# A change to a kernel

A Trainium2 kernel in raw Bass. Each change is traced through the code before it is run; then its result is given, and at the end why.

## The inputs

The reference program's inputs, by name, type and shape:

~~~text
x: float32 [2, 512, 144]
cond_1152: float32 [2, 144]
L0_cond_W_qkv: float32 [144, 432]
L0_cond_b_qkv: float32 [432]
L0_cond_W_proj: float32 [144, 144]
L0_cond_b_proj: float32 [144]
L0_cond_W_fc1: float32 [144, 576]
L0_cond_b_fc1: float32 [576]
L0_cond_W_fc2: float32 [576, 144]
L0_cond_b_fc2: float32 [144]
L0_cond_W_ada: float32 [144, 864]
L0_cond_b_ada: float32 [864]
L1_cond_Wq: float32 [144, 144]
L1_cond_Wk: float32 [144, 144]
L1_cond_Wv: float32 [144, 144]
L1_cond_Wp: float32 [144, 144]
L1_cond_bp: float32 [144]
L1_cond_W1: float32 [144, 576]
L1_cond_b1: float32 [576]
L1_cond_W2: float32 [576, 144]
L1_cond_b2: float32 [144]
L1_cond_Wa: float32 [144, 864]
L1_cond_ba: float32 [864]
~~~

## The kernel

This version passes the check below. Parts that the changes do not touch are left out, as marked.

~~~python
import concourse.bass as bass
import concourse.mybir as mybir
from contextlib import ExitStack
F32 = mybir.dt.float32
F32R = mybir.dt.float32r
BF16 = mybir.dt.bfloat16
U32 = mybir.dt.uint32
ALU = mybir.AluOpType
ACT = mybir.ActivationFunctionType
AX = mybir.AxisListType
P = 128
B, T, C = 2, 512, 144
L = 2
H = 16
D = C // H
FF = 4 * C
NT = T // P
R = C - P
NG = 4
HG = H // NG
# ... lines 21 to 28 left out
SCALE = float(D) ** -0.5
# ... lines 30 to 32 left out
Q_RUNS = [(0, 1, 3), (1, 1, 2), (2, 1, 1)]
K_RUNS = [(0, 3, 1), (0, 2, 1), (0, 1, 1)]
PRODUCTS = 6
MROW = PRODUCTS * D
# ... lines 37 to 49 stand in the diff
        if c >= 1 and c - 1 < NF:
            items.append(("tanh", l, b, c - 1))
# ... lines 52 to 62 stand in the diff
    return (qt + 1) * P if l else T
def first_query(l, kt):
    return kt * P if l else 0
def steps():
# ... lines 67 to 93 stand in the diff
            add("side", "DVE", item, 1500, *([("DVE", (*last, i)) for i in range(2)] if l or k else []))
            add("side", "POOL", item, 960, ("DVE", item))
        elif kind == "norm":
            after = [("POOL", ("stats", *item[1:]))]
            if norm:
                after += [("PE", ("hT", *norm[1:], r)) for r in range(2)]
            norm = item
            add("side", "DVE", item, 1060, *after)
        elif kind == "hT":
            k, r = rest[1:]
            add("side", "PE", item, 250 if r else 850, ("DVE", ("norm", l, b, k)))
# ... lines 105 to 123 stand in the diff
        elif kind == "tanh" and l == 0:
            add("side", "ACT", item, 520, ("DVE", ("fc1", *item[1:])))
        elif kind == "gate":
            add("side", "DVE", item, 620, ("ACT", ("fc1" if l else "tanh", *item[1:])))
    for g in range(GROUPS):
# ... lines 129 to 135 stand in the diff
        add("shift", "PE", ("mT", g), 250, ("POOL", ("msplit", g)))
        add("shift", "ACT", ("mT", g), 480, ("PE", ("mT", g)))
        add("rows", "POOL", ("mT", g), 1000, ("ACT", ("mT", g)))
        for u in range(HG * NT):
            kt = u // HG
            w = T - first_query(l, kt)
            n = g * NT + kt
            add("attend", "PE", ("scores", g, u), w / 2.4 + 60 * l, ("rows", ("mT", g)))
            add("attend", "ACT", ("scores", g, u), w / 1.2 + 60, ("PE", ("scores", g, u)),
                *([("PE", ("pv", (n - 2) // NT, (n - 2) % NT))] if n >= 2 else []))
            if u % HG == HG - 1:
                add("gather", "PE", ("pv", g, kt), w * 1.7 + 140, ("ACT", ("scores", g, u)),
                    *([("ACT", ("oT", g - 1))] if g and kt == 0 else []))
        add("gather", "ACT", ("oT", g), 480, ("PE", ("pv", g, NT - 1)), *([("PE", ("o", g - 1))] if g else []))
        add("gather", "PE", ("o", g), 450, ("ACT", ("oT", g)))
# ... lines 151 to 162 stand in the diff
    at = {q: 0 for q in queues}
    free = {engine: 0 for engine in PREFER}
    done, order = {}, {engine: [] for engine in PREFER}
    bank, before, holder = {}, {}, [(None, None)] * BANKS
    while any(at[q] < len(items) for q, items in queues.items()):
        best = None
        for engine, streams in PREFER.items():
            for rank, stream in enumerate(streams):
                q = (engine, stream)
# ... lines 172 to 181 stand in the diff
                    holds = [s == stream and i is not None and (t is None or t > start)
                             for (i, s), t in zip(holder, left)]
                    group = stream if stream in HOLD else "other"
                    others = [s not in HOLD and i is not None and (t is None or t > start)
                              for (i, s), t in zip(holder, left)]
                    calm = at["PE", "max"] == 0 or at["PE", "attend"] == len(queues["PE", "attend"])
                    used = sum(others) if group == "other" else sum(holds)
                    if used >= HOLD.get(group, 5 if calm else 2):
                        mine = [t for h, t in zip(others if group == "other" else holds, left) if h and t is not None]
# ... lines 191 to 202 left out
        start, _, engine, stream, item, k = best
        at[engine, stream] += 1
        free[engine] = done[engine, item] = start + cost[engine, item]
# ... lines 206 to 212 left out
ORDER, BANK, BEFORE = plan()
def ordinals(kinds):
    return {item: n for n, item in enumerate((item for item in SIDE if item[0] in kinds), 1)}
def two_block_kernel(nc, a, out):
    ctx = ExitStack()
    def sb(name, shape, dt=F32):
        return ctx.enter_context(nc.sbuf_tensor(name, shape, dt))
    def ps(name, shape):
        return ctx.enter_context(nc.psum_tensor(name, shape, F32))
    def sem(name):
        return ctx.enter_context(nc.semaphore(name))
    with ctx:
        ident = sb("ident", [P, P])
# ... lines 226 to 228 left out
        onesb = sb("onesb", [P, T], BF16)
        zerosb = sb("zerosb", [P, T], BF16)
        w_qk = [[sb(f"w_qk{l}{i}", [P, QK], F32R) for i in range(2)] for l in range(L)]
        w_v = [sb(f"w_v{l}", [P, C]) for l in range(L)]
        w_qkv_s = [sb(f"w_qkv_s{l}", [SR, 3 * C], F32R) for l in range(L)]
        w_fc1 = [[sb(f"w_fc1{l}{i}", [P, FF], F32R) for i in range(2)] for l in range(L)]
        w_fc1_s = [sb(f"w_fc1_s{l}", [SR, FF], F32R) for l in range(L)]
        w_proj = [sb(f"w_proj{l}", [P, C]) for l in range(L)]
        w_proj_r = [sb(f"w_proj_r{l}", [R + 1, C]) for l in range(L)]
        w_fc2 = [sb(f"w_fc2{l}", [P, NF, C]) for l in range(L)]
        g_proj = [[sb(f"g_proj{l}{b}", [P, C]) for b in range(B)] for l in range(L)]
        g_proj_r = [[sb(f"g_proj_r{l}{b}", [SR, C]) for b in range(B)] for l in range(L)]
# ... lines 241 to 248 stand in the diff
        stat = sb("stat", [P, NT, 6])
        mean = sb("mean", [P, NT, 2])
        veps = sb("veps", [P, NT])
        rstd = sb("rstd", [P, NT])
        half = sb("half", [P, NT])
        hn = sb("hn", [P, NT, C])
        hT = sb("hT", [P, T])
        hT_p = [sb(f"hT_p{i}", [P, T], F32R) for i in range(2)]
        hT_r = sb("hT_r", [R, T])
        hT_s = sb("hT_s", [SR, T], F32R)
        parts = sb("parts", [P, 3, 3, T], BF16)
        rest = sb("rest", [P, T])
        QS = [sb(f"QS{b}", [P, H, T], BF16) for b in range(B)]
        KS = [sb(f"KS{b}", [P, H, T], BF16) for b in range(B)]
# ... lines 263 to 272 left out
        aT = sb("aT", [P, T])
# ... lines 274 to 278 left out
        w_ada = [flat_xh[:, l * 6 * C:(l + 1) * 6 * C] for l in range(L)]
        w_ada_r = [flat_U[0:R + 1, l * 6 * C:(l + 1) * 6 * C] for l in range(L)]
# ... lines 281 to 283 left out
        raw_r = [[(aT[0:R + 1, 0:3 * C], OT[0:R + 1, 0:3 * C])[l],
                  g_fc2[1][l][0:R + 1, :, :].rearrange("p c n -> p (c n)")[:, 0:FF]] for l in range(L)]
        PB = [ps(f"PB{k}", [P, T]) for k in range(BANKS)]
        OB = ps("OB", [P, T])
        def bank_of(item):
# ... lines 289 to 295 stand in the diff
        fc1_in = [sem(f"fc1_in{l}") for l in range(L)]
        rows_zero = sem("rows_zero")
        filled_first = sem("filled_first")
        filled = sem("filled")
        q_zeroed = [sem(f"q_zeroed{b}") for b in range(B)]
        k_zeroed = [sem(f"k_zeroed{b}") for b in range(B)]
        filled_late = sem("filled_late")
        consts = sem("consts")
        pool_step = sem("pool_step")
        dve_step = sem("dve_step")
        th_ready = sem("th_ready")
# ... lines 307 to 313 stand in the diff
        outputs_filled = sem("outputs_filled")
        stats_ready = sem("stats_ready")
        rstd_ready = sem("rstd_ready")
        normed = sem("normed")
        bank_full = [sem(f"bank_full{k}") for k in range(BANKS)]
        bank_free = [sem(f"bank_free{k}") for k in range(BANKS)]
        high_ready = sem("high_ready")
# ... lines 321 to 327 stand in the diff
        o_ready = sem("o_ready")
        u_ready = sem("u_ready")
        t_ready = sem("t_ready")
# ... lines 331 to 333 left out
        for k in range(BANKS):
            for n, i in enumerate((i for i in ORDER["PE"] if BANK.get(i) == k), 1):
# ... lines 336 to 338 left out
        QKN = ordinals(("qk",))
        GATE = ordinals(("gate",))
        HTN = ordinals(("hT",))
        GELU_U = {i: n for n, i in enumerate((i for i in SIDE if i[0] == "fc1" and i[1] == 0), 1)}
        NSTACK = len(Q_RUNS) + len(K_RUNS)
        def full(eng, item):
            eng.wait_ge(bank_full[BANK[item]], nth[item])
        def released(eng, item):
            eng.wait_ge(bank_free[BANK[item]], nth[item])
        def attended(eng, g, kt):
            eng.wait_ge(pv_done, g * NT + kt + 1)
# ... lines 350 to 376 left out
        def _(sp):
            sp.dma_start(cond[:, 0, :], a["cond_1152"][0:P]).then_inc(cond_in, 16)
            sp.dma_start(cond_r[0:R, 0, :], a["cond_1152"][P:C]).then_inc(cond_in, 16)
# ... lines 380 to 395 stand in the diff
            sp.dma_start(raw_r[0][0][R:R + 1], row(a["L0_cond_b_qkv"])).then_inc(qkv_in[0], 16)
            sp.dma_start(w_v[0][:, :], w[0:P, QK:3 * C]).then_inc(qkv_in[0], 16)
            load_ada(0, 1)
            load_x(1)
            sp.wait_ge(filled, 1)
# ... lines 401 to 403 left out
            def load_fc1(l):
                w1, b1 = (a[n] for n in names[l][2:4])
                sp.dma_start(raw[l][1], w1[0:P, :]).then_inc(fc1_in[l], 16)
                sp.dma_start(raw_r[l][1][0:R], w1[P:C, :]).then_inc(fc1_in[l], 16)
                sp.dma_start(raw_r[l][1][R:R + 1], row(b1)).then_inc(fc1_in[l], 16)
            def load_out(l):
                wp, bp, _, _, w2, b2 = (a[n] for n in names[l])
                sp.dma_start(w_proj[l][:, :], wp[0:P, :]).then_inc(proj_in[l], 16)
                sp.dma_start(w_proj_r[l][0:R], wp[P:C, :]).then_inc(proj_in[l], 16)
                sp.dma_start(w_proj_r[l][R:R + 1], row(bp)).then_inc(proj_in[l], 16)
                sp.dma_start(w_fc2[l][:, 0:4, :], w2[0:4 * P, :].rearrange("(c p) n -> p c n", p=P)).then_inc(proj_in[l], 16)
                sp.dma_start(w_fc2[l][0:FW[4], 4, :], w2[4 * P:FF, :]).then_inc(proj_in[l], 16)
                sp.dma_start(w_fc2[l][FW[4]:FW[4] + 1, 4, :], row(b2)).then_inc(proj_in[l], 16)
            def load_rest(part):
                if part == 0:
                    load_fc1(0)
                    for i, name in enumerate(("L1_cond_Wq", "L1_cond_Wk")):
# ... lines 421 to 432 stand in the diff
                kind, *args = item
# ... lines 434 to 478 stand in the diff
            chain = [0]
            def link(ins):
# ... lines 481 to 487 stand in the diff
            link(nc.gpsimd.memset(mask_kq[:, :], 0.0))
            nc.gpsimd.affine_select(out=ident[:, :], in_=ident[:, :], compare_op=ALU.not_equal, fill=1.0,
                                    base=0, pattern=[[-1, P]], channel_multiplier=1)
            nc.gpsimd.affine_select(out=identb[:, :], in_=identb[:, :], compare_op=ALU.not_equal, fill=1.0,
                                    base=0, pattern=[[-1, P]], channel_multiplier=1)
            nc.gpsimd.memset(half[:, :], -0.5).then_inc(consts, 1)
            nc.gpsimd.affine_select(out=mask_qk[:, :], in_=mask_qk[:, :], compare_op=ALU.is_ge, fill=NEG,
                                    base=0, pattern=[[-1, P]], channel_multiplier=1)
            nc.gpsimd.affine_select(out=mask_kq[:, :], in_=mask_kq[:, :], compare_op=ALU.is_ge, fill=NEG,
                                    base=0, pattern=[[1, P]], channel_multiplier=-1).then_inc(consts, 1)
            nc.gpsimd.memset(raw_r[1][0], 0.0)
            nc.gpsimd.memset(w_qkv_s[1][:, :].bitcast(F32), 0.0)
            for l in range(L):
# ... lines 501 to 506 stand in the diff
                pool.wait_ge(gw_filled, 1)
                g = gates[l][b]
                nc.gpsimd.tensor_tensor(g_proj[l][b][:, :], w_proj[l][:, :], g[:, 0, :], ALU.mult)
                nc.gpsimd.tensor_tensor(g_proj_r[l][b][0:R + 1, :], w_proj_r[l][:, :], g[0:R + 1, 0, :], ALU.mult)
# ... lines 511 to 514 left out
            for item in ORDER["POOL"]:
                kind, *args = item
                if kind == "stats":
                    l, b, k = args
                    pool.wait_ge(stats_ready, STATS[item])
                    if STATS[item] == 1:
# ... lines 521 to 528 stand in the diff
                        link(ins)
                        for i in range(L):
                            for j in range(B):
# ... lines 532 to 535 left out
                elif kind == "wsplit":
                    l, k = args
                    pool.wait_ge(high_w, 2 * l + k + 1)
                    low_values(nc.gpsimd, l, k, link).then_inc(low_w[2 * l + k], 1)
                    pool.wait_ge(low_w[2 * l + k], 1)
# ... lines 541 to 553 left out
                elif kind == "mT":
                    g, = args
                    l, b, h = lb(g)
                    released(pool, item)
# ... lines 558 to 572 stand in the diff
                    l, k = args
                    act.wait_ge(fc1_in[l] if k else qkv_in[l], 48 if k else (96 if l else 64))
                    act.wait_ge(filled if l or k else filled_first, 1)
                    for whole, high, low in pieces(l, k):
                        nc.scalar.activation(high, whole, ACT.Copy)
                    r, s = raw_r[l][k], (w_qkv_s, w_fc1_s)[k][l]
                    if k:
                        ins = nc.scalar.activation(s[32:32 + R + 1, :], r, ACT.Copy)
# ... lines 581 to 585 left out
                elif kind == "hT":
# ... lines 587 to 589 left out
                    m = (mod_r if r else mod)[l]
                    dst, n = (hT_r, R) if r else (hT, P)
                    nc.scalar.activation(dst[:, :], bank_of(item)[0:n, :], ACT.Identity, scale=m[:, k, SC, b:b + 1],
                                         bias=m[:, k, SH, b:b + 1]).then_inc(bank_free[BANK[item]], 1)
                elif kind == "qk":
                    l, b, c = args
                    full(act, item)
                    if QKN[item] > 3:
# ... lines 598 to 605 stand in the diff
                    if g >= 2:
                        act.wait_ge(m_in[g % 2], 16 * (g // 2))
                    nc.scalar.activation(mT[:, g % 2, :], bank_of(item).bitcast(BF16)[0:3 * HG, 0:T],
                                         ACT.Copy).then_inc(bank_free[BANK[item]], 1)
                elif kind == "scores":
                    g, u = args
                    kt, j = divmod(u, HG)
                    full(act, item)
# ... lines 614 to 616 left out
                    nc.scalar.activation(probs[:, kt % 2, j, q0:T], bank_of(item)[:, q0:T],
                                         ACT.Exp, scale=SCALE).then_inc(bank_free[BANK[item]], 1)
                elif kind == "oT":
# ... lines 620 to 623 left out
                    if g == 0:
                        act.wait_ge(low_w[2], 1)
                    nc.scalar.activation(OT[:, :], OB[:, :], ACT.Copy).then_inc(o_ready, 1)
                elif kind == "aT":
                    l, b, r = args
                    full(act, item)
                    if (l, b, r) == (0, 0, 1):
                        act.wait_ge(outputs_filled, 1)
                    dst, n = (aT_r[0:R, :], R) if r else (aT[:, :], P)
                    nc.scalar.activation(dst, bank_of(item)[0:n, :], ACT.Copy).then_inc(bank_free[BANK[item]], 1)
                elif kind == "fc1":
                    l, b, c = args
                    full(act, item)
# ... lines 637 to 642 stand in the diff
                                         scale=0.5).then_inc(bank_free[BANK[item]], 1)
                elif kind == "tanh":
# ... lines 645 to 649 left out
        def _(dve):
# ... lines 651 to 658 left out
            nc.vector.tensor_scalar(cond[:, 1, :], cond[:, 0, :], 0.5, None, ALU.mult)
            nc.vector.tensor_scalar(cond_r[0:R, 1, :], cond_r[0:R, 0, :], 0.5, None, ALU.mult).then_inc(silu_ready, 1)
# ... lines 661 to 663 left out
            dve.wait_ge(th_ready, 1)
            dve.wait_ge(silu_ready, 1)
# ... lines 666 to 671 stand in the diff
            nc.vector.memset(aT_r[:, :], 1.0).then_inc(outputs_filled, 1)
            last_norm = None
            for item in ORDER["DVE"]:
                kind, *args = item
                bank = bank_of(item) if item in BANK else None
# ... lines 677 to 699 stand in the diff
                    nc.vector.tensor_copy(gates[l][b][:, :, :], bank[:, 0:2 * C].rearrange("p (k c) -> p k c", k=2)
                                          ).then_inc(bank_free[BANK[item]], 1)
                elif kind == "stats":
# ... lines 703 to 715 left out
                elif kind == "norm":
                    l, b, k = args
                    dve.wait_ge(rstd_ready, STATS[("stats", l, b, k)])
                    dve.wait_ge(stats_ready, STATS[("stats", l, b, k)])
# ... lines 720 to 727 left out
                elif kind == "hT":
                    l, b, k, r = args
                    released(dve, item)
                    if r:
                        nc.vector.tensor_copy(hT_s[64:64 + R, :], hT_r[:, :])
                        link(nc.vector.tensor_copy(hT_s[0:R, :], hT_r[:, :]))
                        nc.vector.tensor_tensor(hT_s[32:32 + R, :], hT_r[:, :], hT_s[0:R, :].bitcast(F32),
                                                ALU.subtract).then_inc(split, 1)
                    else:
                        link(nc.vector.tensor_copy(hT_p[0][:, :], hT[:, :]))
                        nc.vector.tensor_tensor(hT_p[1][:, :], hT[:, :], hT_p[0][:, :].bitcast(F32),
                                                ALU.subtract).then_inc(split, 1)
                elif kind == "qk":
                    l, b, c = args
                    w = QKW[c]
                    dve.wait_ge(high_ready, QKN[item])
                    if QKN[item] > 1:
                        dve.wait_ge(parts_ready, QKN[item] - 1)
                    hi, mid, lo = (parts[0:w, c, i, :] for i in range(3))
                    nc.vector.tensor_tensor(rest[0:w, :], bank[0:w, :], hi, ALU.subtract).then_inc(bank_free[BANK[item]], 1)
                    released(dve, item)
                    link(nc.vector.tensor_copy(mid, rest[0:w, :]))
                    nc.vector.tensor_tensor(lo, rest[0:w, :], mid, ALU.subtract).then_inc(parts_ready, 1)
                elif kind == "v":
# ... lines 752 to 755 left out
                    nc.vector.tensor_copy(V[b][:, 2 * i:2 * i + 2, :, 0:D],
                                          bank[:, 0:2 * C].rearrange("p (t h d) -> p t h d", t=2, h=H)
                                          ).then_inc(bank_free[BANK[item]], 1)
                elif kind == "max":
# ... lines 760 to 764 left out
                    nc.vector.tensor_reduce(negm[:, g % 2, qt, j:j + 1], bank[:, 0:keys_of(g // (B * NG), qt)],
                                            AX.X, ALU.max, negate=True).then_inc(bank_free[BANK[item]], 1)
                elif kind == "o":
# ... lines 768 to 770 left out
                    if l == 0 and g % NG == 0:
                        for i in ((1,) if b else (0, 2)):
                            dve.wait_ge(low_w[i], 1)
# ... lines 774 to 777 left out
                    nc.vector.tensor_tensor(at[b][:, :, h * D:(h + HG) * D].rearrange("p t (j d) -> p t j d", j=HG),
                                            o[:, :, :, 0:D], rden[:, :, :, None].to_broadcast([P, NT, HG, D]),
                                            ALU.mult).then_inc(bank_free[BANK[item]], 1)
                elif kind in ("proj", "fc2"):
# ... lines 782 to 785 left out
                    ins.then_inc(bank_free[BANK[item]], 1)
# ... lines 787 to 802 left out
        def _(pe):
            pe.wait_ge(consts, 2)
            def wide_product(bank, w, w_s, c0, n):
                cols = slice(c0, c0 + n)
                nc.tensor.matmul(bank[0:n, :], w[0][:, cols], hT_p[0][:, :], start=True, stop=False)
                nc.tensor.matmul(bank[0:n, :], w[0][:, cols], hT_p[1][:, :], start=False, stop=False)
                nc.tensor.matmul(bank[0:n, :], w[1][:, cols], hT_p[0][:, :], start=False, stop=False)
                return nc.tensor.matmul(bank[0:n, :], w_s[:, cols], hT_s[:, :], start=False, stop=True)
            for item in ORDER["PE"]:
                kind, *args = item
                if item in BEFORE:
# ... lines 814 to 844 stand in the diff
                    pe.wait_ge(normed, NORM[("norm", l, b, k)])
                    for t in range(NT):
                        src = hn[:, t, P:C] if r else hn[:, t, 0:P]
                        n = R if r else P
                        ins = nc.tensor.transpose(bank[0:n, t * P:(t + 1) * P], src, ident[:, :])
# ... lines 850 to 856 stand in the diff
                    l, b, i = args
                    for t in range(2):
                        tok = slice((2 * i + t) * P, (2 * i + t + 1) * P)
                        o = bank[:, t * C:(t + 1) * C]
                        nc.tensor.matmul(o, hT[:, tok], w_v[l][:, :], start=True, stop=False)
                        ins = nc.tensor.matmul(o, hT_s[:, tok], w_qkv_s[l][:, QK:3 * C], start=False, stop=True)
                    ins.then_inc(filled_bank, 1)
                elif kind == "max":
# ... lines 865 to 877 stand in the diff
                    ins = nc.tensor.matmul(o[:, 0:w], q, KS[b][0:KROWS, h + j, 0:w], start=True, stop=(l == 0))
                    if l:
                        ins = nc.tensor.matmul(o[:, w - P:w], identb[:, :], mask_qk[:, :], start=False, stop=True)
                    ins.then_inc(filled_bank, 1)
                elif kind == "mT":
                    g, = args
                    pe.wait_ge(msplit_ready, g + 1)
                    for t in range(NT):
                        ins = nc.tensor.transpose(bank.bitcast(BF16)[0:3 * HG, t * P:(t + 1) * P],
                                                  msp[:, t, :, :].rearrange("p s j -> p (s j)"), identb[:, :])
                    ins.then_inc(filled_bank, 1)
                elif kind == "scores":
# ... lines 890 to 899 left out
                    ins.then_inc(filled_bank, 1)
# ... lines 901 to 916 left out
                elif kind == "o":
# ... lines 918 to 921 left out
                    ins.then_inc(filled_bank, 1)
                elif kind == "aT":
                    l, b, r = args
                    released(pe, ("o", (l * B + b + 1) * NG - 1))
                    for t in range(NT):
                        src = at[b][:, t, P:C] if r else at[b][:, t, 0:P]
                        n = R if r else P
                        ins = nc.tensor.transpose(bank[0:n, t * P:(t + 1) * P], src, ident[:, :])
                    ins.then_inc(filled_bank, 1)
                elif kind == "proj":
                    l, b, i = args
                    pe.wait_ge(gated, l * B + b + 1)
                    for r in range(2):
                        released(pe, ("aT", l, b, r))
                    for t in range(2):
                        tok = slice((2 * i + t) * P, (2 * i + t + 1) * P)
                        o = bank[:, t * C:(t + 1) * C]
                        nc.tensor.matmul(o, aT[:, tok], g_proj[l][b][:, :], start=True, stop=False)
                        ins = nc.tensor.matmul(o, aT_r[:, tok], g_proj_r[l][b][:, :], start=False, stop=True)
# ... lines 941 to 947 stand in the diff
                    l, b, i = args
                    pe.wait_ge(g_ready, GATE[("gate", l, b, NF - 1)])
                    pe.wait_ge(filled_late, 1)
                    for t in range(2):
                        tok = slice((2 * i + t) * P, (2 * i + t + 1) * P)
                        for c in range(NF):
                            w = SR if c == NF - 1 else P
                            ins = nc.tensor.matmul(bank[:, t * C:(t + 1) * C], U[0:w, c, tok], g_fc2[l][b][0:w, c, :],
                                                   start=(c == 0), stop=(c == NF - 1))
                    ins.then_inc(filled_bank, 1)
# ... lines 958 to 971 left out
~~~

## The check

Each version is built for the chip and then run in the instruction-level simulator with its race detector on. The run must end, and the outputs must be finite and agree with the reference within bounds. A version can fail by a data race, a semaphore race, a deadlock, NaN or inf, wrong values, a read of memory that it has not written, or a refusal by the build. The simulator fills memory that was never written with NaN and refuses most reads of bytes that still belong to an earlier tile.

## Change 1, to the kernel above

~~~diff
--- before.py
+++ after.py
@@ -37,13 +37,11 @@
 KROWS = 96
 SH, SC, GA = 0, 1, 2
 def head_items(l, b):
-    return ([("stats", l, b, 0), ("norm", l, b, 0), ("hT", l, b, 0, 0), ("hT", l, b, 0, 1)]
-            + [("qk", l, b, c) for c in range(3)] + [("v", l, b, i) for i in range(2)])
-def ada_items(l, k):
-    return [("arow", l, k), ("acol", l, k)]
+    return ([("stats", l, b, 0), ("norm", l, b, 0), ("hT", l, b, 0, 1), ("hT", l, b, 0, 0)]
+            + [("qk", l, b, c) for c in (2, 0, 1)] + [("v", l, b, i) for i in range(2)])
 def tail_items(l, b):
     items = [("aT", l, b, 0), ("aT", l, b, 1), ("proj", l, b, 0), ("proj", l, b, 1),
-             ("stats", l, b, 1), ("norm", l, b, 1), ("hT", l, b, 1, 0), ("hT", l, b, 1, 1)]
+             ("stats", l, b, 1), ("norm", l, b, 1), ("hT", l, b, 1, 1), ("hT", l, b, 1, 0)]
     for c in range(NF + 2):
         if c < NF:
             items.append(("fc1", l, b, c))
@@ -52,11 +50,11 @@
         if c >= 2:
             items.append(("gate", l, b, c - 2))
     return items + [("fc2", l, b, 0), ("fc2", l, b, 1)]
-SIDE = ([("wsplit", 0, 0)] + ada_items(0, 0) + head_items(0, 0) + ada_items(0, 1)
-        + [("agate", 0, b) for b in range(B)] + [("wsplit", 0, 1), ("wsplit", 1, 0), ("wsplit", 1, 1)]
-        + head_items(0, 1) + ada_items(1, 0) + ada_items(1, 1) + [("agate", 1, b) for b in range(B)]
+SIDE = ([("acol", 0, 0), ("wsplit", 0, 0)] + head_items(0, 0) + head_items(0, 1)
         + tail_items(0, 0) + head_items(1, 0) + tail_items(0, 1) + head_items(1, 1)
         + tail_items(1, 0) + tail_items(1, 1))
+WEIGHTS = ([("acol", 0, 1), ("wsplit", 0, 1), ("wsplit", 1, 0), ("wsplit", 1, 1), ("acol", 1, 0), ("acol", 1, 1)]
+           + [("agate", l, b) for l in range(L) for b in range(B)])
 GROUPS = L * B * NG
 BANKS = 7
 def keys_of(l, qt):
@@ -67,27 +65,32 @@
     out = []
     def add(stream, engine, item, ns, *after):
         out.append((stream, engine, item, ns, after))
-    cost = {"arow": (1900, 520), "acol": (600, 350), "agate": (600, 370), "v": (1000, 370),
-            "proj": (1150, 370), "fc2": (2900, 370)}
+    cost = {"acol": (800, 350), "agate": (1150, 370), "v": (1000, 370), "proj": (1150, 370), "fc2": (2900, 370)}
+    loaded = {("acol", 0, 0): 5500, ("acol", 0, 1): 10000, ("wsplit", 0, 0): 7500, ("wsplit", 0, 1): 12000,
+              ("wsplit", 1, 0): 14000, ("wsplit", 1, 1): 16000, ("acol", 1, 0): 18000, ("agate", 0, 0): 9000,
+              ("agate", 1, 0): 18000}
     norm = None
-    for item in SIDE:
+    for item in SIDE + WEIGHTS:
         kind, l, *rest = item
         b = rest[0]
+        stream = "side" if item in SIDE else "weights"
         if kind in cost:
-            after = {"arow": [], "acol": [("DVE", ("arow", l, b))],
-                     "agate": [("DVE", ("arow", l, 0)), ("DVE", ("arow", l, 1))],
-                     "v": [("DVE", ("hT", l, b, 0, 1))],
-                     "proj": [("ACT", ("aT", l, b, 0)), ("ACT", ("aT", l, b, 1))],
+            after = {"acol": [], "agate": [],
+                     "v": [("DVE", ("hT", l, b, 0, 0))],
+                     "proj": [("ACT", ("aT", l, b, 0)), ("ACT", ("aT", l, b, 1)), ("POOL", ("agate", l, b))],
                      "fc2": [("DVE", ("gate", l, b, NF - 1))]}[kind]
-            add("side", "PE", item, cost[kind][0], *after)
-            add("side", "DVE", item, cost[kind][1], ("PE", item))
+            add(stream, "PE", item, cost[kind][0], *after, loaded.get(item, 0))
+            add(stream, "DVE", item, cost[kind][1], ("PE", item))
             if kind == "agate":
-                add("side", "POOL", item, 3200, ("DVE", item))
+                add(stream, "POOL", item, 3200, ("DVE", item), 50000)
             if kind == "fc2" and l == L - 1:
                 add("side", "SP", item, 500, ("DVE", item))
         elif kind == "wsplit":
-            add("side", "ACT", item, 1600)
-            add("side", "POOL" if rest + [l] != [0, 0] else "DVE", item, 3500 if rest + [l] != [0, 0] else 1100, ("ACT", item))
+            add(stream, "ACT", item, 1700, loaded[item])
+            if stream == "side":
+                add(stream, "DVE", item, 1100, ("ACT", item))
+            else:
+                add(stream, "POOL", item, 6500 if b else 3500, ("ACT", item), 25000)
         elif kind == "stats":
             k = rest[1]
             last = ("proj", l, b) if k else ("fc2", l - 1, b)
@@ -105,19 +108,19 @@
             add("side", "ACT", item, 660, ("PE", item), ("DVE", ("acol", l, k)))
             add("side", "DVE", item, 1350 if r else 1050, ("ACT", item))
         elif kind == "qk":
-            add("side", "PE", item, 860, ("DVE", ("hT", l, b, 0, 1)))
+            add("side", "PE", item, 860, ("DVE", ("hT", l, b, 0, 0)), ("POOL", ("wsplit", l, 0)) if l else ("DVE", ("wsplit", 0, 0)))
             add("side", "ACT", item, 480, ("PE", item))
             add("side", "DVE", item, 1700, ("ACT", item))
             c = rest[1]
-            after = [("PE", ("scores", (b + 1) * NG - 1, 15))] if l and c == 2 else []
-            add("side", "SP", item, 500 if c < 2 else 6500, ("DVE", item), *after)
+            after = [("PE", ("scores", (b + 1) * NG - 1, 15))] if l and c < 2 else []
+            add("side", "SP", item, (4500, 6000, 900)[c], ("DVE", item), *after)
         elif kind == "aT":
             add("side", "PE", item, 250 if rest[1] else 450, ("DVE", ("o", (l * B + b + 1) * NG - 1)))
             add("side", "ACT", item, 480, ("PE", item))
         elif kind == "fc1":
             c = rest[1]
-            mlp = [("DVE", ("gate", *((l, 0) if b else (l - 1, 1)), c))] if l or b else []
-            add("side", "PE", item, 860, ("DVE", ("hT", l, b, 1, 1)))
+            mlp = [("DVE", ("gate", *((l, 0) if b else (l - 1, 1)), c))] if l or b else [("POOL", ("wsplit", 1, 1)), ("PE", ("agate", 1, B - 1))]
+            add("side", "PE", item, 860, ("DVE", ("hT", l, b, 1, 0)), ("POOL", ("wsplit", l, 1)))
             add("side", "ACT", item, 960, ("PE", item), *mlp)
             if l == 0:
                 add("side", "DVE", item, 1000, ("ACT", item))
@@ -129,7 +132,7 @@
         l, b = g // (B * NG), g // NG % B
         for u in range(HG * NT):
             w = keys_of(l, u % NT)
-            add("max", "PE", ("max", g, u), w / 2.4 + 60 * l, ("SP", ("qk", l, b, 2)))
+            add("max", "PE", ("max", g, u), w / 2.4 + 60 * l, ("SP", ("qk", l, b, 1)))
             add("max", "DVE", ("max", g, u), w / 0.96 + 65, ("PE", ("max", g, u)),
                 *([("POOL", ("msplit", g - 2))] if g >= 2 else []))
         add("shift", "POOL", ("msplit", g), 900, ("DVE", ("max", g, 15)), *([("PE", ("mT", g - 1))] if g else []))
@@ -151,12 +154,12 @@
         add("gather", "DVE", ("o", g), 500, ("PE", ("o", g)))
     return out
 READER = {"hT": "ACT", "qk": "DVE", "fc1": "ACT", "aT": "ACT", "mT": "ACT", "scores": "ACT"}
-PREFER = {"PE": ("shift", "gather", "side", "attend", "max"), "ACT": ("shift", "gather", "side", "attend"),
-          "DVE": ("gather", "side", "max"), "POOL": ("rows", "shift", "side"), "SP": ("side",)}
+PREFER = {"PE": ("shift", "gather", "side", "attend", "max", "weights"), "ACT": ("shift", "gather", "side", "attend", "weights"),
+          "DVE": ("gather", "side", "max", "weights"), "POOL": ("rows", "shift", "side", "weights"), "SP": ("side",)}
 HOLD = {"attend": 3, "max": 2}
 HANDOVER = 220
 def plan():
-    queues, cost, after = {}, {}, {}
+    queues, cost, after, inf = {}, {}, {}, float("inf")
     for stream, engine, item, ns, follows in steps():
         queues.setdefault((engine, stream), []).append(item)
         cost[engine, item], after[engine, item] = ns, follows
@@ -172,10 +175,17 @@
                 if q not in queues or at[q] == len(queues[q]):
                     continue
                 item = queues[q][at[q]]
-                ends = [done.get(("POOL", x) if e == "rows" else (e, x)) for e, x in after[engine, item]]
-                if None in ends:
+                ends = []
+                for follow in after[engine, item]:
+                    if isinstance(follow, int):
+                        ends.append(follow)
+                    elif follow[0] == "rows":
+                        ends.append(done.get(("POOL", follow[1]), inf) + 2000 + HANDOVER)
+                    else:
+                        ends.append(done.get(follow, inf) + HANDOVER)
+                start = max([free[engine], *ends])
+                if start == inf:
                     continue
-                start = max([free[engine], *(t + HANDOVER + 2000 * (e == "rows") for t, (e, _) in zip(ends, after[engine, item]))])
                 k = None
                 if engine == "PE" and item[0] != "pv":
                     left = [None if i is None else done.get((READER.get(i[0], "DVE"), i)) for i, _ in holder]
@@ -241,8 +251,8 @@
         g_fc2 = [[sb(f"g_fc2{l}{b}", [P, NF, C]) for b in range(B)] for l in range(L)]
         cond = sb("cond", [P, 4, B])
         cond_r = sb("cond_r", [R + 1, 4, B])
-        ada_row = [sb(f"ada_row{l}", [B, 6 * C]) for l in range(L)]
-        pick = sb("pick", [B, B, P])
+        cond_w = sb("cond_w", [P, B, P])
+        cond_wr = sb("cond_wr", [R + 1, B, P])
         mod = [sb(f"mod{l}", [P, 2, 2, B]) for l in range(L)]
         mod_r = [sb(f"mod_r{l}", [R, 2, 2, B]) for l in range(L)]
         X = [sb(f"X{b}", [P, NT, C]) for b in range(B)]
@@ -289,7 +299,7 @@
             return PB[BANK[item]][:, :]
         scratch = nc.dram_tensor("qk_parts", [L, B, 2, 3, D, H, T], BF16, kind="Internal").ap()
         cond_in = sem("cond_in")
-        ada_in = [[sem(f"ada_in{l}{k}") for k in range(2)] for l in range(L)]
+        ada_in = [[sem(f"ada_in{l}{k}") for k in range(2 - l)] for l in range(L)]
         x_in = [sem(f"x_in{b}") for b in range(B)]
         qkv_in = [sem(f"qkv_in{l}") for l in range(L)]
         proj_in = [sem(f"proj_in{l}") for l in range(L)]
@@ -307,7 +317,7 @@
         silu_ready = sem("silu_ready")
         high_w = sem("high_w")
         low_w = [sem(f"low_w{l}{k}") for l in range(L) for k in range(2)]
-        pick_ready = sem("pick_ready")
+        wide_ready = sem("wide_ready")
         split = sem("split")
         gw_filled = sem("gw_filled")
         gated = sem("gated")
@@ -321,7 +331,6 @@
         parts_ready = sem("parts_ready")
         parts_out = sem("parts_out")
         stacked = [[sem(f"stacked{p}{i}") for i in range(2)] for p in range(L * B)]
-        ones_in = sem("ones_in")
         msplit_ready = sem("msplit_ready")
         m_in = [sem(f"m_in{i}") for i in range(2)]
         pv_done = sem("pv_done")
@@ -380,16 +389,16 @@
             row = lambda v: v.rearrange("(a n) -> a n", a=1)
             ada = [("L0_cond_W_ada", "L0_cond_b_ada"), ("L1_cond_Wa", "L1_cond_ba")]
             qkv = [[("L0_cond_W_qkv", i * C) for i in range(3)], [("L1_cond_Wq", 0), ("L1_cond_Wk", 0), ("L1_cond_Wv", 0)]]
-            def load_ada(l, k):
-                w, bias = (a[n] for n in ada[l])
-                cols = slice(k * 3 * C, (k + 1) * 3 * C)
+            def load_ada(l, k, n=1):
+                w, bias = (a[name] for name in ada[l])
+                cols = slice(k * 3 * C, (k + n) * 3 * C)
                 sp.dma_start(w_ada[l][:, cols], w[0:P, cols]).then_inc(ada_in[l][k], 16)
                 sp.dma_start(w_ada_r[l][0:R, cols], w[P:C, cols]).then_inc(ada_in[l][k], 16)
                 sp.dma_start(w_ada_r[l][R:R + 1, cols], row(bias)[:, cols]).then_inc(ada_in[l][k], 16)
             def load_x(b):
                 sp.dma_start(X[b][:, :, :], a["x"][b].rearrange("(t p) c -> p t c", p=P)).then_inc(x_in[b], 16)
+            load_x(0)
             load_ada(0, 0)
-            load_x(0)
             w = a["L0_cond_W_qkv"]
             sp.dma_start(raw[0][0], w[0:P, 0:QK]).then_inc(qkv_in[0], 16)
             sp.dma_start(raw_r[0][0][0:R], w[P:C, :]).then_inc(qkv_in[0], 16)
@@ -421,12 +430,11 @@
                         sp.dma_start(raw[1][0][:, i * C:(i + 1) * C], a[name][0:P, :]).then_inc(qkv_in[1], 16)
                     for i, name in enumerate(("L1_cond_Wq", "L1_cond_Wk", "L1_cond_Wv")):
                         sp.dma_start(raw_r[1][0][0:R, i * C:(i + 1) * C], a[name][P:C, :]).then_inc(qkv_in[1], 16)
+                    sp.dma_start(w_v[1][:, :], a["L1_cond_Wv"][0:P, :]).then_inc(qkv_in[1], 16)
                     load_fc1(1)
+                    load_ada(1, 0, 2)
                 else:
                     load_out(0)
-                    sp.dma_start(w_v[1][:, :], a["L1_cond_Wv"][0:P, :]).then_inc(qkv_in[1], 16)
-                    load_ada(1, 0)
-                    load_ada(1, 1)
                     load_out(1)
             load_rest(0)
             for item in ORDER["SP"]:
@@ -434,45 +442,44 @@
                 if kind == "qk":
                     l, b, c = args
                     sp.wait_ge(parts_ready, QKN[item])
-                    if c < 2:
-                        sp.dma_start(scratch[l, b, c, :, 0:D - 1].rearrange("s d h t -> (d h) s t"),
-                                     parts[:, c, :, :]).then_inc(parts_out, 16)
+                    if c == 2:
+                        for i in range(2):
+                            sp.dma_start(scratch[l, b, i, :, D - 1].rearrange("s h t -> h s t"),
+                                         parts[i * H:(i + 1) * H, 2, :, :]).then_inc(parts_out, 16)
                         continue
-                    for i in range(2):
-                        sp.dma_start(scratch[l, b, i, :, D - 1].rearrange("s h t -> h s t"),
-                                     parts[i * H:(i + 1) * H, 2, :, :]).then_inc(parts_out, 16)
-                    sp.wait_ge(parts_out, 64 * (QKN[item] // 3))
-                    sp.wait_ge(rows_zero, 2)
-                    if l == 0:
-                        sp.wait_ge(q_zeroed[b], 1)
-                        sp.wait_ge(k_zeroed[b], 1)
+                    sp.dma_start(scratch[l, b, c, :, 0:D - 1].rearrange("s d h t -> (d h) s t"),
+                                 parts[:, c, :, :]).then_inc(parts_out, 16)
+                    sp.wait_ge(parts_out, 64 * (l * B + b) + 48 + 16 * c)
+                    if c == 0:
+                        sp.wait_ge(rows_zero, 2)
+                    if l:
+                        full(sp, ("scores", (b + 1) * NG - 1, HG * NT - 1))
                     else:
-                        full(sp, ("scores", (b + 1) * NG - 1, HG * NT - 1))
+                        sp.wait_ge((k_zeroed if c else q_zeroed)[b], 1)
+                    dst, runs = (KS[b], K_RUNS) if c else (QS[b], Q_RUNS)
+                    if l == 0 and c:
+                        sp.dma_start(dst[MROW:MROW + 3, :, :],
+                                     onesb[0:3, None, :].to_broadcast([3, H, T])).then_inc(stacked[b][0], 16)
                     for i, (h0, h1) in enumerate(((0, HG), (HG, H))):
                         done = stacked[l * B + b][i]
-                        for dst, which, runs in ((QS[b], 0, Q_RUNS), (KS[b], 1, K_RUNS)):
-                            row0 = 0
-                            for first, n, times in runs:
-                                src = scratch[l, b, which, first:first + n, :, h0:h1, :]
-                                if times > 1:
-                                    src = src.to_broadcast([times, D, h1 - h0, T])
-                                rows = D * n * times
-                                sp.dma_start(dst[row0:row0 + rows, h0:h1, :], src).then_inc(done, 16)
-                                row0 += rows
-                        if l:
-                            sp.dma_start(QS[b][MROW:MROW + 3, h0:h1, :],
+                        row0 = 0
+                        for first, n, times in runs:
+                            src = scratch[l, b, c, first:first + n, :, h0:h1, :]
+                            if times > 1:
+                                src = src.to_broadcast([times, D, h1 - h0, T])
+                            rows = D * n * times
+                            sp.dma_start(dst[row0:row0 + rows, h0:h1, :], src).then_inc(done, 16)
+                            row0 += rows
+                        if l and c == 0:
+                            sp.dma_start(dst[MROW:MROW + 3, h0:h1, :],
                                          zerosb[0:3, None, :].to_broadcast([3, h1 - h0, T])).then_inc(done, 16)
-                        elif i == 0:
-                            sp.dma_start(KS[b][MROW:MROW + 3, :, :],
-                                         onesb[0:3, None, :].to_broadcast([3, H, T])).then_inc(ones_in, 16)
-                    if l == 0 and b == 0:
+                    if (l, b, c) == (0, 0, 1):
                         load_rest(1)
                 elif kind == "fc2":
                     l, b, i = args
                     released(sp, item)
                     sp.dma_start(out[b, 2 * i * P:2 * (i + 1) * P, :].rearrange("(t p) c -> p t c", p=P),
                                  X[b][:, 2 * i:2 * i + 2, :]).then_inc(stored, 16)
-            sp.wait_ge(ones_in, 32)
             sp.wait_ge(stored, 16 * 2 * B)
         @block.gpsimd
         def _(pool):
@@ -481,7 +488,6 @@
                 chain[0] += 1
                 ins.then_inc(pool_step, 1)
                 pool.wait_ge(pool_step, chain[0])
-            nc.gpsimd.memset(zerosb[:, :], 0.0).then_inc(rows_zero, 1)
             nc.gpsimd.memset(ident[:, :], 0.0)
             nc.gpsimd.memset(identb[:, :], 0.0)
             nc.gpsimd.memset(mask_qk[:, :], 0.0)
@@ -501,6 +507,7 @@
                 ins = nc.gpsimd.memset(w_fc1_s[l][:, :].bitcast(F32), 0.0)
             ins.then_inc(filled, 1)
             nc.gpsimd.memset(onesb[0:3, :], 1.0).then_inc(rows_zero, 1)
+            nc.gpsimd.memset(zerosb[0:3, :], 0.0).then_inc(rows_zero, 1)
             def gate_weights(l, b):
                 released(pool, ("agate", l, b))
                 pool.wait_ge(proj_in[l], 16 * 6)
@@ -521,8 +528,9 @@
                         pool.wait_ge(consts, 1)
                     nc.gpsimd.tensor_tensor(rstd[:, :], veps[:, :], half[:, :], ALU.pow).then_inc(rstd_ready, 1)
                     if STATS[item] == 1:
-                        nc.gpsimd.memset(KS[0][0:KROWS, :, :].bitcast(U32), 0).then_inc(k_zeroed[0], 1)
-                        nc.gpsimd.memset(KS[1][0:KROWS, :, :].bitcast(U32), 0).then_inc(k_zeroed[1], 1)
+                        for i in range(B):
+                            nc.gpsimd.memset(QS[i][0:KROWS, :, :].bitcast(U32), 0).then_inc(q_zeroed[i], 1)
+                            nc.gpsimd.memset(KS[i][0:KROWS, :, :].bitcast(U32), 0).then_inc(k_zeroed[i], 1)
                         for i in range(L):
                             for j in range(B):
                                 ins = nc.gpsimd.memset(g_proj_r[i][j][:, :], 0.0)
@@ -558,15 +566,9 @@
                     pool.dma_start(QS[b][MROW:MROW + 3, h:h + HG, :], mT[:, g % 2, :]).then_inc(m_in[g % 2], 16)
         @block.scalar
         def _(act):
-            act.wait_ge(rows_zero, 1)
-            def zero_queries(b):
-                nc.scalar.activation(QS[b][0:KROWS, :, :].bitcast(F32),
-                                     zerosb[0:KROWS, None, :].to_broadcast([KROWS, H, T]).bitcast(F32),
-                                     ACT.Copy).then_inc(q_zeroed[b], 1)
             act.wait_ge(silu_ready, 1)
             nc.scalar.activation(cond[:, 2, :], cond[:, 1, :], ACT.Tanh)
             nc.scalar.activation(cond_r[0:R, 2, :], cond_r[0:R, 1, :], ACT.Tanh).then_inc(th_ready, 1)
-            zero_queries(0)
             for item in ORDER["ACT"]:
                 kind, *args = item
                 if kind == "wsplit":
@@ -598,8 +600,6 @@
                         act.wait_ge(parts_out, 64 * ((QKN[item] - 1) // 3))
                     w = QKW[c]
                     nc.scalar.activation(parts[0:w, c, 0, :], bank_of(item)[0:w, :], ACT.Copy).then_inc(high_ready, 1)
-                    if QKN[item] == 3:
-                        zero_queries(1)
                 elif kind == "mT":
                     g, = args
                     full(act, item)
@@ -637,6 +637,10 @@
                     last_use = ("gate", *before(l, b), c)
                     if last_use in GATE:
                         act.wait_ge(g_ready, GATE[last_use])
+                    if (l, b, c) == (0, 0, 0):
+                        act.wait_ge(low_w[3], 1)
+                        full(act, ("acol", 1, 1))
+                        full(act, ("agate", 1, B - 1))
                     w = FW[c]
                     nc.scalar.activation(U[0:w, c, :], bank_of(item)[0:w, :], ACT.Tanh if l else ACT.Square, scale=0.5)
                     nc.scalar.activation(xh[0:w, c, :], bank_of(item)[0:w, :], ACT.Copy,
@@ -666,6 +670,11 @@
             nc.vector.scalar_tensor_tensor(cond[:, 3, :], cond[:, 2, :], 1.0, cond[:, 1, :], ALU.add, ALU.mult)
             nc.vector.scalar_tensor_tensor(cond_r[0:R, 3, :], cond_r[0:R, 2, :], 1.0, cond_r[0:R, 1, :],
                                            ALU.add, ALU.mult).then_inc(silu_ready, 1)
+            dve.wait_ge(silu_ready, 2)
+            for b in range(B):
+                nc.vector.tensor_copy(cond_w[:, b, :], cond[:, 3, b:b + 1].to_broadcast([P, P]))
+                ins = nc.vector.tensor_copy(cond_wr[:, b, :], cond_r[:, 3, b:b + 1].to_broadcast([R + 1, P]))
+            ins.then_inc(wide_ready, 1)
             for b in range(B):
                 nc.vector.memset(V[b][:, :, :, D:VW], 1.0)
             nc.vector.memset(OB[:, :], 0.0)
@@ -677,23 +686,13 @@
                 if kind == "wsplit":
                     dve.wait_ge(high_w, 1)
                     low_values(nc.vector, 0, 0, lambda ins: None).then_inc(low_w[0], 1)
-                elif kind == "arow":
-                    l, k = args
-                    full(dve, item)
-                    nc.vector.tensor_copy(ada_row[l][:, k * 3 * C:(k + 1) * 3 * C],
-                                          bank[0:B, 0:3 * C]).then_inc(bank_free[BANK[item]], 1)
                 elif kind == "acol":
                     l, k = args
                     full(dve, item)
-                    for dst, n, at0 in ((mod[l], P, 0), (mod_r[l], R, 4)):
+                    for dst, n, at0 in ((mod[l], P, 0), (mod_r[l], R, 2 * B)):
                         nc.vector.tensor_copy(dst[:, k, SH, :], bank[0:n, at0:at0 + B])
                         ins = nc.vector.tensor_scalar(dst[:, k, SC, :], bank[0:n, at0 + B:at0 + 2 * B], 1.0, None, ALU.add)
                     ins.then_inc(bank_free[BANK[item]], 1)
-                    if (l, k) == (0, 0):
-                        dve.wait_ge(consts, 1)
-                        for b in range(B):
-                            ins = nc.vector.tensor_copy(pick[:, b, :], ident[0:B, b:b + 1].to_broadcast([B, P]))
-                        ins.then_inc(pick_ready, 1)
                 elif kind == "agate":
                     l, b = args
                     full(dve, item)
@@ -814,31 +813,26 @@
                     released(pe, BEFORE[item])
                 bank = bank_of(item) if item in BANK else None
                 filled_bank = bank_full[BANK[item]] if item in BANK else None
-                if kind == "arow":
+                if kind == "acol":
                     l, k = args
                     pe.wait_ge(silu_ready, 2)
-                    pe.wait_ge(ada_in[l][k], 48)
-                    cols = slice(k * 3 * C, (k + 1) * 3 * C)
-                    nc.tensor.matmul(bank[0:B, 0:3 * C], cond[:, 3, :], w_ada[l][:, cols], start=True, stop=False)
-                    nc.tensor.matmul(bank[0:B, 0:3 * C], cond_r[:, 3, :], w_ada_r[l][:, cols],
-                                     start=False, stop=True).then_inc(filled_bank, 1)
-                elif kind == "acol":
-                    l, k = args
-                    released(pe, ("arow", l, k))
-                    for s in range(2):
-                        c0 = (3 * k + s) * C
-                        nc.tensor.transpose(bank[:, s * B:(s + 1) * B], ada_row[l][:, c0:c0 + P], ident[0:B, 0:B])
-                        ins = nc.tensor.transpose(bank[0:R, (2 + s) * B:(3 + s) * B], ada_row[l][:, c0 + P:c0 + C],
-                                                  ident[0:B, 0:B])
+                    pe.wait_ge(ada_in[l][0 if l else k], 48)
+                    for r, n in enumerate((P, R)):
+                        for s in range(2):
+                            cols = slice((3 * k + s) * C + r * P, (3 * k + s) * C + r * P + n)
+                            o = bank[0:n, (2 * r + s) * B:(2 * r + s + 1) * B]
+                            nc.tensor.matmul(o, w_ada[l][:, cols], cond[:, 3, :], start=True, stop=False)
+                            ins = nc.tensor.matmul(o, w_ada_r[l][:, cols], cond_r[:, 3, :], start=False, stop=True)
                     ins.then_inc(filled_bank, 1)
                 elif kind == "agate":
                     l, b = args
-                    pe.wait_ge(pick_ready, 1)
+                    pe.wait_ge(wide_ready, 1)
                     for k in range(2):
-                        released(pe, ("arow", l, k))
+                        pe.wait_ge(ada_in[l][0 if l else k], 48)
                         c0 = (3 * k + GA) * C
-                        ins = nc.tensor.matmul(bank[:, k * C:(k + 1) * C], pick[:, b, :], ada_row[l][:, c0:c0 + C],
-                                               start=True, stop=True)
+                        o = bank[:, k * C:(k + 1) * C]
+                        nc.tensor.matmul(o, cond_w[:, b, :], w_ada[l][:, c0:c0 + C], start=True, stop=False)
+                        ins = nc.tensor.matmul(o, cond_wr[:, b, :], w_ada_r[l][:, c0:c0 + C], start=False, stop=True)
                     ins.then_inc(filled_bank, 1)
                 elif kind == "hT":
                     l, b, k, r = args
@@ -850,7 +844,7 @@
                     ins.then_inc(filled_bank, 1)
                 elif kind == "qk":
                     l, b, c = args
-                    pe.wait_ge(split, HTN[("hT", l, b, 0, 1)])
+                    pe.wait_ge(split, HTN[("hT", l, b, 0, 0)])
                     pe.wait_ge(low_w[2 * l], 1)
                     wide_product(bank, w_qk[l], w_qkv_s[l], c * P, QKW[c]).then_inc(filled_bank, 1)
                 elif kind == "v":
@@ -865,13 +859,8 @@
                     g, u = args
                     l, b, h = lb(g)
                     j, qt = divmod(u, NT)
-                    if u == 0:
-                        if g % NG == 0:
-                            pe.wait_ge(stacked[g // NG][0], 16 * (NSTACK + (l > 0)))
-                        elif g % NG == 1:
-                            pe.wait_ge(stacked[g // NG][1], 16 * (NSTACK + (l > 0)))
-                    if l == 0 and u == 0 and g % NG == 0:
-                        pe.wait_ge(ones_in, 16 * (b + 1))
+                    if u == 0 and g % NG < 2:
+                        pe.wait_ge(stacked[g // NG][g % NG], 16 * (NSTACK + (l or g % NG == 0)))
                     w = keys_of(l, qt)
                     o = bank
                     q = QS[b][0:KROWS, h + j, qt * P:(qt + 1) * P]
@@ -941,7 +930,7 @@
                     ins.then_inc(filled_bank, 1)
                 elif kind == "fc1":
                     l, b, c = args
-                    pe.wait_ge(split, HTN[("hT", l, b, 1, 1)])
+                    pe.wait_ge(split, HTN[("hT", l, b, 1, 0)])
                     pe.wait_ge(low_w[2 * l + 1], 1)
                     wide_product(bank, w_fc1[l], w_fc1_s[l], c * P, FW[c]).then_inc(filled_bank, 1)
                 elif kind == "fc2":
~~~

### Trace

**Step 1. The hunks in order.**
- Item lists: `hT` runs r=1 then r=0, `qk` runs c = 2, 0, 1, `arow` is gone, and `WEIGHTS` becomes a separate stream.
- `steps`/`plan`: integer earliest times, new dependencies, and a `weights` queue of lowest rank.
- Buffers: `ada_row` and `pick` go, `cond_w` and `cond_wr` come. Semaphores: `ada_in[1]` has one entry, `pick_ready` becomes `wide_ready`, and `ones_in` goes.
- SP: `x` loads first, `w_v[1]` and all of `w_ada[1]` load in `load_rest(0)`, and Q and K are stacked at separate items.
- Pool: `zerosb[0:3]` is filled later, and Pool zeroes QS as well as KS. ACT loses `zero_queries` and gains three waits at fc1 (0,0,0).
- DVE: wide copies of cond are added, and `arow` and `pick` are removed.
- PE: `acol` and `agate` are computed directly from `w_ada`; the waits for qk, fc1 and max change.

**Step 2. parts_out.** Per (l,b), c=2 issues two DMAs (32), c=0 one (48), c=1 one (64). The wait is `64 * (l * B + b) + 48 + 16 * c`. For p=0 that gives 48 at c=0 and 64 at c=1. For p=3 it gives 240 and 256. Each equals everything issued so far, so no later DMA can fill in for an earlier one. ACT reuses `parts` after `64 * ((QKN-1)//3)`: ordinals 4 to 6 wait 64 and 10 to 12 wait 192, all DMAs of the earlier sets. At c=0 the source `scratch[l,b,0]` includes row D-1, which c=2 wrote inside those 48.

**Step 3. stacked.** `NSTACK` is 6. In layer 0, entry 0 receives three Q runs, the ones row and three K runs: 7 DMAs, 112. Entry 1 receives 6, 96. PE waits `16 * (NSTACK + (l or g % NG == 0))`: g%NG=0 gives 6+True = 7 and g%NG=1 gives 6+False = 6. In layer 1 each entry gets the zeros DMA, so 7, and `l` gives 7. The ones DMA covers all heads and is waited on at the first group, ahead of every later max on PE.

**Step 4. Are the stack destinations free and filled?** Layer 0 waits `q_zeroed[b]` at c=0 and `k_zeroed[b]` at c=1, each incremented by its own Pool memset. `rows_zero` reaches 2 only after both constant rows, and c=0 waits 2 before either DMA reads them; c=1 follows on SP. Only partitions 0:3 of `zerosb` are written, and the printed readers take `zerosb[0:3]`. In layer 1 both c=0 and c=1 wait for the last layer-0 scores of that batch on PE, after every max and scores read of QS and KS.

**Step 5. Load counts.** `qkv_in[1]` gets 2 + 3 + 1 = 6 DMAs, 96, which ACT waits for. `load_ada(1, 0, 2)` gives three DMAs, 48, on `ada_in[1][0]`; PE waits `ada_in[l][0 if l else k]` for 48. Columns 0:864 land at offset 864 of `flat_xh`, ending at 1728 of 2560.

**Step 6. New cond operands.** `cond_wr` copies all 17 rows of `cond_r[:, 3, ...]`. Who wrote row R? The STT writes 0:R only. The printed Pool and ACT preambles and the SP cond loads do not touch it, and the old `arow` contracted over it on PE. Its writer thus lies among the omitted DVE lines, before this copy on the same queue. The Trainium skill (VectorE page) says a same-engine read after write needs a semaphore; `dve.wait_ge(silu_ready, 2)` is that wait, on the STT queued behind it. `wide_ready` sits on the last copy of a FIFO engine, and PE waits on it.

**Step 7. acol and agate arithmetic.** For r=0 the columns (3k+s)·144 to +128 go to `bank[0:128, 2s:2s+2]`. For r=1, 16 columns go to `bank[0:16, 4+2s:...]`. DVE reads at 0 and at 2*B = 4, with SH=0 and SC=1 matching s. The stationary is [128,128] or [17,n], the moving [128,2] or [17,2]. Four groups share a bank and each `start=True` clears bits there. Does that lose sums? The skill's PSUM page says bits are cleared, not data, and each group is closed before the next begins. agate writes 144 columns per k, 288 in all, with the gate row broadcast by `cond_w` and the bias through row R.

**Step 8. Swapped hT order.** HTN gives r=1 the odd number and r=0 the even, so qk and fc1 waiting for r=0 cover both parts. v follows qk on PE. Might ACT or DVE overwrite hT or hT_s while v reads? `full(act, item)` needs the next transposes, which follow v on PE, and DVE follows ACT through `released`. The omitted wait in norm on old `hn` readers may name only r=1. Even so, DVE's own r=0 item, which waits `released`, precedes the next norm.

**Step 9. Aliased weights.** fc1 (0,0,0) overwrites U and xh, which hold `w_ada`. ACT waits full on acol(1,1) and agate(1,1); PE order puts every other reader before these. `low_w[3]` covers the last split. `g_fc2[1][l]` holds the raw fc1 rows; Pool writes it at agate(1,b), behind its own wsplit items, which waited `high_w`. aT is reached through DVE o, which waits `low_w[0]`; OT waits `low_w[2]`. The `raw` definitions are left out, so other aliases cannot be read. The earlier `w_ada[1]` load has no printed writer to meet.

**Step 10. Deadlock from the separate stream.** ACT oT(0) waits `low_w[2]` with no such entry in `plan`. Pool wsplit starts at 25000: costs 6500, 3500, 6500 end near 41500, apart from small Pool items. oT(0) needs the stacks (10500 after the last qk parts), 16 maxes and 16 scores, so it lies later. In plan time Pool's (1,0) split therefore precedes it, and nothing ahead of it on Pool needs ACT work after oT(0). Pool agate waits `proj_in`, issued after SP's qk(0,0,1); that needs only Pool's first stats and memsets, well before 50000. fc1 on ACT has plan dependencies for wsplit(1,1) and agate(1,1); qk and fc1 on PE have them for their splits; proj has one for POOL agate. `high_w` counts keep the order 00, 01, 10, 11, as ACT times 7500 and 12000 onward give.

**Step 11. Removed pieces and space.** The `pick` block took DVE's `consts` wait with it, and no printed DVE line reads ident. Removed bytes, 2·3456 + 1024, exceed the added 2048.

**Step 12. Weighing.** No fault follows from the printed lines. The riskiest new access is fc1's first write over `w_ada` in U and xh, closed by `full(act, ("agate", 1, B - 1))`. Remaining doubt lies in unseen aliases and in plan order. The forecast is a pass.

Verdict before the run: it passes the check (chance of passing: 82 in 100).

### Result

The version passed the check.

## Why change 1 passed

A near version deadlocked:

~~~text
DeadlockException: Deadlock detected!
simulate(): machine quiescent with 23 timeline(s) still parked — deadlock:
  core 0 I-1642: parked on SemWait { wait: SyncWait { sync_type: semaphore, id: 147, ant_name: Some("bank_free2"), wait_mode: sem_ge_imm, wait_value: Some(1), wait_reg: None }, receive_overhead_ns: 7 }
  core 0 I-255: parked on SemWait { wait: SyncWait { sync_type: semaphore, id: 135, ant_name: Some("stats_ready"), wait_mode: sem_ge_imm, wait_value: Some(2), wait_reg: None }, receive_overhead_ns: 35 }
[cut]
~~~

From that version to this one:

~~~diff
--- before.py
+++ after.py
@@ -431,9 +431,9 @@
                     for i, name in enumerate(("L1_cond_Wq", "L1_cond_Wk", "L1_cond_Wv")):
                         sp.dma_start(raw_r[1][0][0:R, i * C:(i + 1) * C], a[name][P:C, :]).then_inc(qkv_in[1], 16)
+                    sp.dma_start(w_v[1][:, :], a["L1_cond_Wv"][0:P, :]).then_inc(qkv_in[1], 16)
                     load_fc1(1)
                     load_ada(1, 0, 2)
                 else:
                     load_out(0)
-                    sp.dma_start(w_v[1][:, :], a["L1_cond_Wv"][0:P, :]).then_inc(qkv_in[1], 16)
                     load_out(1)
             load_rest(0)
~~~

The place that could most easily have broken is ACT's `("wsplit", 1, 0)`. It waits for `qkv_in[1]` at 96, which is six DMAs of 16. The change moves that item out of `SIDE` into `WEIGHTS`, where `loaded` lets it start at 14000, so nothing in `plan` puts it behind the `qk` items of (0, 0). The load of `w_v[1]` now stands in `load_rest(0)`, which SP issues before its item loop, so all six DMAs depend on no later ACT work.

In the near version the sixth stood in `load_rest(1)`. SP reaches that only after `("qk", 0, 0, 1)`, which waits for `parts_ready`, and so for ACT's high parts. If ACT's order has the split before one of those items, ACT waits for SP and SP waits for ACT. The only differing lines are this load's place. The message shows waits for `bank_free2` at 1 and `stats_ready` at 2, both early values. These are likely downstream of the stopped ACT; the message is cut and names no pair, and the planned order is not printed.

The earlier kernel also loaded `w_v[1]` in `load_rest(1)`, but its `SIDE` listed `("wsplit", 1, 0)` after `head_items(0, 0)`. The deciding rule is from the code: in-order queues must not wait for a DMA issued behind their own later work.

On a chip. No chip run of this version is shown, and a pass in the simulator leaves that open.

The trace in hindsight. The forecast was right. Step 5 decided it in part: it recounted six DMAs and 96, but never asked where SP issues the sixth relative to ACT's split. Step 10, the deadlock step, checked `low_w[2]` and `proj_in` and left out `qkv_in[1]`. Step 10 is false in "that needs only Pool's first stats and memsets": SP's `("qk", 0, 0, 1)` also waits for `parts_ready` at its ordinal and `parts_out` at 64, so it needs ACT and DVE work. Its place for `oT(0)` after Pool's split was an estimate of an unprinted plan. Its "10500 after the last qk parts" is also loose: 4500 and 6000 run from the c=0 parts, and the c=1 parts come later. Step 7 gives the stationary as [128,128] or [17,n], but for r=1 the first one is [128,16]; the sums are unaffected. Step 6 rested on left-out lines for row R, and step 9 on a left-out `raw`. The pass settles plan order and those doubts for the simulator only.

To carry over. When a weight-preparation item moves to a freely scheduled stream, check for every DMA in its wait count that the issuing queue reaches that DMA without needing work placed behind the item on its own engine.
